# Transformer over graph nodes: edge attention, experts, dense attention, GAT, feed-forward

A Trainium2 kernel in raw Bass, and a series of changes to it. Each change is traced through the code, then its result is given.

`program` loads X into SBUF and passes it through stages, each built from blocks in which every engine has its own instruction stream. Several blocks loop `PAIRS` times over two node groups, u = 0 and 1, and order their engines mostly with one semaphore per u, waited for at j or j + 1. Within the vector engine a `Steps` object counts instructions: `mark` adds an increment, and `done` adds an increment and a wait for the whole count so far. In `gat_stage`, vector takes eight edge keys per partition at a time, gpsimd gathers table rows with indirect DMAs, scalar takes exponentials, and tensor sums one-hot matmuls in three PSUM banks. Semaphores taken through `Space` are cleared when their stage ends, and an all-engine barrier follows.

## The inputs

The reference program's inputs, by name, type and shape:

~~~text
x: float32 [16, 512, 128]
adj: float32 [512, 512]
L0_gnn_W_lin: float32 [128, 128]
L0_gnn_W_val: float32 [128, 128]
L0_gnn_a: float32 [4, 32]
L0_gnn_W_out: float32 [128, 128]
L0_gnn_src: int32 [256]
L0_gnn_dst: int32 [256]
L0_ffn_router_w: float32 [8, 128]
L0_ffn_w1: float32 [8, 341, 128]
L0_ffn_w2: float32 [8, 128, 341]
L0_ffn_w3: float32 [8, 341, 128]
L1_gnn_Wq: float32 [128, 128]
L1_gnn_bq: float32 [128]
L1_gnn_Wk: float32 [128, 128]
L1_gnn_bk: float32 [128]
L1_gnn_Wv: float32 [128, 128]
L1_gnn_bv: float32 [128]
L1_gnn_Wo: float32 [128, 128]
L1_gnn_bo: float32 [128]
L1_gnn_alpha: float32 []
L1_gnn_gamma: float32 []
L1_ffn_W_gat: float32 [128, 16]
L1_ffn_att_src: float32 [4, 4]
L1_ffn_att_dst: float32 [4, 4]
L1_ffn_b_gat: float32 [16]
L1_ffn_ln_gamma: float32 [16]
L1_ffn_ln_beta: float32 [16]
L1_ffn_W1: float32 [4, 128, 256]
L1_ffn_b1: float32 [4, 256]
L1_ffn_W2: float32 [4, 256, 128]
L1_ffn_b2: float32 [4, 128]
L1_ffn_edge_index: int32 [2, 524288]
~~~

## The kernel

This version passes the check below. Parts that the changes do not touch are left out, as marked.

~~~python
from contextlib import ExitStack
import numpy as np
import concourse.bass as bass
from concourse import mybir
ALU = mybir.AluOpType
ACT = mybir.ActivationFunctionType
AX = mybir.AxisListType.X
F32 = mybir.dt.float32
BF16 = mybir.dt.bfloat16
I32 = mybir.dt.int32
P = 128
BATCH, NODES, C = 16, 512, 128
TOKENS = BATCH * NODES
TILES = TOKENS // P
GT = NODES // P
GROUPS = BATCH
PAIRS = GROUPS // 2
LN_EPS = 1e-5
SRC_NODES = TOKENS
class Steps:
    def __init__(self, eng, sem, base=0):
        self.eng, self.sem, self.base, self.n = eng, sem, base, 0
    def mark(self, ins):
        self.n += 1
        ins.then_inc(self.sem, 1)
    def done(self, ins):
        self.n += 1
        ins.then_inc(self.sem, 1)
        self.eng.wait_ge(self.sem, self.base + self.n)
def spread(ap, n):
    return ap.unsqueeze(2).to_broadcast([*ap.shape, n])
class Space:
    def __init__(self, nc, ctx, stage):
        self.nc, self.ctx, self.stage = nc, ctx, stage
        self.taken = []
        ctx.callback(self.release)
    def release(self):
        if self.taken:
            self.nc.clear_and_free_semaphores(self.taken)
            self.nc.all_engine_barrier()
    def sb(self, name, shape, dt=F32):
        return self.ctx.enter_context(self.nc.sbuf_tensor(f"{self.stage}_{name}", shape, dt))
    def ps(self, name, shape, dt=F32):
        return self.ctx.enter_context(self.nc.psum_tensor(f"{self.stage}_{name}", shape, dt))
    def sem(self, name):
        self.taken.append(self.nc.alloc_semaphore(f"{self.stage}_{name}"))
        return self.taken[-1]
    def sems(self, name, n=2):
        return [self.sem(f"{name}{i}") for i in range(n)]
def constants(nc, ctx):
    sp = Space(nc, ctx, "const")
    ident = sp.sb("ident", [P, P])
    ident16 = sp.sb("ident16", [P, P], BF16)
    minus_half = sp.sb("minus_half", [P, GT])
    ones = sp.sb("ones", [P, P])
    cleared, drawn = sp.sem("cleared"), sp.sem("drawn")
    with nc.Block() as block:
        @block.gpsimd
        def _(pool):
            pool.memset(ident[:], 0.0).then_inc(cleared, 1)
            pool.memset(minus_half[:], -0.5)
            pool.memset(ones[:], 1.0)
            pool.wait_ge(cleared, 1)
            pool.affine_select(out=ident[:], in_=ident[:], compare_op=ALU.not_equal, fill=1.0, base=0,
                               pattern=[[-1, P]], channel_multiplier=1).then_inc(drawn, 1)
            pool.wait_ge(drawn, 1)
            pool.tensor_copy(ident16[:], ident[:])
    return {"ident": ident, "ident16": ident16, "minus_half": minus_half, "ones": ones}
def normalise(nc, stage, k, X, xnT, w_small, small, width):
    with ExitStack() as ctx:
        sp = Space(nc, ctx, stage)
        total, mean = sp.sb("total", [P, 2, GT]), sp.sb("mean", [P, 2, GT])
        centred, squares = sp.sb("centred", [P, 2, GT, C]), sp.sb("squares", [P, 2, GT, C])
        sqsum, var, rstd = (sp.sb(n, [P, 2, GT]) for n in ("sqsum", "var", "rstd"))
        xn, xT = sp.sb("xn", [P, 2, GT, C]), sp.sb("xT", [P, 2, NODES])
        psT = sp.ps("psT", [P, 2, 512])
        psS = sp.ps("psS", [P, 2, 512])
        s_link = sp.sem("link")
        s_centred, s_squared, s_var, s_rstd = (sp.sems(n) for n in ("s_centred", "s_squared", "s_var", "s_rstd"))
        s_normed, s_turned, s_xT, s_small, s_kept = (
            sp.sems(n) for n in ("s_normed", "s_turned", "s_xT", "s_small", "s_kept"))
        with nc.Block() as block:
            @block.vector
            def _(dve):
                with dve.Fori(0, PAIRS) as j:
                    link = Steps(dve, s_link, j * 6)
                    for u in range(2):
                        x4 = X[:, bass.ds((2 * j + u) * GT, GT), :]
                        link.done(nc.vector.tensor_reduce(total[:, u], x4, AX, ALU.add))
                        link.done(nc.vector.tensor_scalar(mean[:, u], total[:, u], 1.0 / C, None, ALU.mult))
                        nc.vector.tensor_tensor(centred[:, u], x4, spread(mean[:, u], C),
                                                ALU.subtract).then_inc(s_centred[u], 1)
                    for u in range(2):
                        dve.wait_ge(s_squared[u], j + 1)
                        link.done(nc.vector.tensor_reduce(sqsum[:, u], squares[:, u], AX, ALU.add))
                        nc.vector.tensor_scalar(var[:, u], sqsum[:, u], 1.0 / C, LN_EPS, ALU.mult,
                                                ALU.add).then_inc(s_var[u], 1)
                    for u in range(2):
                        dve.wait_ge(s_rstd[u], j + 1)
                        dve.wait_ge(s_turned[u], j)
                        nc.vector.tensor_tensor(xn[:, u], centred[:, u], spread(rstd[:, u], C),
                                                ALU.mult).then_inc(s_normed[u], 1)
            @block.gpsimd
            def _(pool):
                with pool.Fori(0, PAIRS) as j:
                    for u in range(2):
                        pool.wait_ge(s_centred[u], j + 1)
                        pool.tensor_tensor(squares[:, u], centred[:, u], centred[:, u],
                                           ALU.mult).then_inc(s_squared[u], 1)
                    for u in range(2):
                        pool.wait_ge(s_var[u], j + 1)
                        pool.tensor_tensor(rstd[:, u], var[:, u], k["minus_half"][:],
                                           ALU.pow).then_inc(s_rstd[u], 1)
            @block.tensor
            def _(pe):
                with pe.Fori(0, PAIRS) as j:
                    for u in range(2):
                        pe.wait_ge(s_normed[u], j + 1)
                        pe.wait_ge(s_xT[u], j)
                        for t in range(GT):
                            last = nc.tensor.transpose(psT[:, u, t * P:(t + 1) * P], xn[:, u, t, :], k["ident"][:])
                        last.then_inc(s_turned[u], 1)
                    for u in range(2):
                        if w_small is None:
                            continue
                        pe.wait_ge(s_xT[u], j + 1)
                        pe.wait_ge(s_kept[u], j)
                        for t in range(GT):
                            last = nc.tensor.matmul(psS[:, u, t * width:(t + 1) * width], xT[:, u, t * P:(t + 1) * P],
                                                    w_small, start=True, stop=True)
                        last.then_inc(s_small[u], 1)
            @block.scalar
            def _(act):
                with act.Fori(0, PAIRS) as j:
                    for u in range(2):
                        g = 2 * j + u
                        act.wait_ge(s_turned[u], j + 1)
                        if w_small is not None:
                            act.wait_ge(s_small[u], j)
                            nc.scalar.copy(xT[:, u, :], psT[:, u, :])
                        nc.scalar.copy(xnT[:, bass.ds(g * NODES, NODES)], psT[:, u, :]).then_inc(s_xT[u], 1)
                    for u in range(2):
                        if w_small is None:
                            continue
                        g = 2 * j + u
                        act.wait_ge(s_small[u], j + 1)
                        nc.scalar.copy(small[:, bass.ds(g * GT, GT), :],
                                       psS[:, u, 0:GT * width].rearrange("p (t w) -> p t w", t=GT)).then_inc(s_kept[u], 1)
def top_two(dve, link, sp, logits, rank, d, both, m, n):
    eq, one = sp.sb("eq", [P, TILES, n]), sp.sb("one", [P, TILES, n])
# ... lines 151 to 163 left out
    link.done(dve.tensor_tensor(both[:], both[:], eq[:], ALU.add))
def gates_of(nc, stage, logits, n, eps, gate_parts):
    with ExitStack() as ctx:
        sp = Space(nc, ctx, stage)
# ... lines 168 to 173 left out
            def _(pool):
                pool.iota(rank_i[:], [[-1, n]], base=n, channel_multiplier=0).then_inc(s_rank, 1)
            @block.scalar
            def _(act):
                act.wait_ge(s_d, 1)
                nc.scalar.activation(e[:], d[:], ACT.Exp).then_inc(s_e, 1)
# ... lines 180 to 201 left out
def experts(nc, stage, k, X, xnT, gate_parts, n, cuts, first, second, load, act_func, b2=None):
    w1, w3 = first
    hidden = sum(c for _, c in cuts)
    K = n * len(cuts)
    with ExitStack() as ctx:
# ... lines 207 to 211 left out
        S, T, H = (sp.sb(x, [P, 2, NODES]) for x in ("S", "T", "H"))
# ... lines 213 to 225 left out
        with nc.Block() as block:
            @block.sync
            def _(sp_eng):
                loads = load(sp_eng, s_load)
                sp_eng.wait_ge(s_load, loads)
            @block.gpsimd
            def _(pool):
                pool.memset(picks_f[:], 0.0).then_inc(s_picks0, 1)
                for part in range(3):
                    pool.wait_ge(s_picks0, part + 1)
                    pool.affine_select(out=picks_f[:], in_=picks_f[:], compare_op=ALU.not_equal, fill=1.0,
                                       base=-part * n, pattern=[[-1, n], [0, P]],
                                       channel_multiplier=1).then_inc(s_picks0, 1)
                pool.wait_ge(s_picks0, 4)
                pool.tensor_copy(picks[:], picks_f[:]).then_inc(s_picks, 1)
                with pool.Fori(0, PAIRS) as j:
                    for u in range(2):
                        g = 2 * j + u
                        pool.wait_ge(s_gturn[u], j)
                        pool.tensor_copy(gate_now[:, u], gate_parts[:, bass.ds(g * GT, GT), :, :]
                                         .rearrange("p t a e -> p t (a e)")).then_inc(s_now[u], 1)
# ... lines 247 to 298 left out
            def _(act):
                with act.Fori(0, PAIRS) as j:
                    for u in range(2):
                        at = lambda per, i: j * (2 * per) + max(u * per + i, 0)
                        act.wait_ge(s_gturn[u], j + 1)
                        nc.scalar.copy(gT[:, u, :], psX16[0:3 * n, :]).then_inc(s_gT[u], 1)
                        for i in range(K):
                            e, rows = i // len(cuts), cuts[i % len(cuts)][1]
                            act.wait_ge(s_up, at(K, i + 1))
                            act.wait_ge(s_T, at(K, i - 1))
                            b = act_func[1](i)
                            kw = {"bias": b} if b is not None else {}
                            nc.scalar.activation(S[0:rows, i % 2, :], ps1[0:rows, i % 2, :], act_func[0],
                                                 **kw).then_inc(s_S, 1)
                        act.wait_ge(s_down, at(K, K))
                        nc.scalar.copy(yT[:, u, :], acc[:]).then_inc(s_y[u], 1)
            @block.vector
            def _(dve):
                with dve.Fori(0, PAIRS) as j:
                    for u in range(2):
# ... lines 319 to 333 left out
                        dve.wait_ge(s_yturn[u], j + 1)
                        x4 = X[:, bass.ds(g * GT, GT), :]
                        nc.vector.tensor_tensor(x4, x4, psX[:].rearrange("p (t c) -> p t c", t=GT),
                                                ALU.add).then_inc(s_added[u], 1)
class Loads:
    def __init__(self, pairs):
        self.pairs = pairs
        self.total = 16 * len(pairs)
    def __call__(self, eng, sem):
        for dst, src in self.pairs:
            eng.dma_start(dst, src).then_inc(sem, 16)
        return self.total
def load_now(nc, name, pairs):
    with ExitStack() as ctx:
        sem = Space(nc, ctx, name).sem("loaded")
        block = ctx.enter_context(nc.Block())
        @block.sync
        def _(sp_eng):
            for dst, src in pairs:
                sp_eng.dma_start(dst, src).then_inc(sem, 16)
            sp_eng.wait_ge(sem, 16 * len(pairs))
def moe_stage(nc, k, X, xnT, A):
    E, hid = 8, 341
    cuts = [(0, 128), (128, 128), (256, hid - 256)]
    with ExitStack() as ctx:
        sp = Space(nc, ctx, "moe")
        router = sp.sb("router", [P, E])
        logits = sp.sb("logits", [P, TILES, E])
# ... lines 362 to 369 left out
        for c, (c0, r) in enumerate(cuts):
            pairs.append((w2v[0:r, :, c, :], A["w2T"][:, c0:c0 + r, :].rearrange("e h d -> h e d")))
        experts(nc, "moe_mix", k, X, xnT, parts, E, cuts, (w1, w3), w2, Loads(pairs), (ACT.Silu, lambda i: None))
def edge_attention_stage(nc, k, X, A):
    EDGES, HEADS, DH = 256, 4, 32
    EC = EDGES // P
    with ExitStack() as ctx:
        sp = Space(nc, ctx, "edge")
        W_linT, W_valT, W_outT = (sp.sb(n, [C, C]) for n in ("W_linT", "W_valT", "W_outT"))
        a_blocks = sp.sb("a_blocks", [C, HEADS])
# ... lines 380 to 398 left out
        with nc.Block() as block:
            @block.sync
            def _(eng):
                n = 0
                for dst, src in ((W_linT, A["W_linT"]), (W_valT, A["W_valT"]), (W_outT, A["W_outT"]),
                                 (src_col_i, A["src"].rearrange("(p e) -> p e", e=EC)),
                                 (dst_col_i, A["dst"].rearrange("(p e) -> p e", e=EC)),
                                 (src_row_i, A["src"].unsqueeze(0).to_broadcast([P, EDGES])),
                                 (dst_row_i, A["dst"].unsqueeze(0).to_broadcast([P, EDGES]))):
                    eng.dma_start(dst[:], src).then_inc(s_load, 16)
                    n += 1
                eng.wait_ge(s_zero, 1)
                for h in range(HEADS):
                    eng.dma_start(a_blocks[h * DH:(h + 1) * DH, h:h + 1],
                                  A["a"][h].unsqueeze(1)).then_inc(s_load, 16)
                    n += 1
                eng.wait_ge(s_load, 16 * n)
            loads = 16 * (7 + HEADS)
            @block.gpsimd
            def _(pool):
                pool.iota(node_i[:], [[1, GT]], base=0, channel_multiplier=GT).then_inc(s_iota, 1)
                pool.iota(nodes_i[:], [[1, GT], [GT, P]], base=0, channel_multiplier=0).then_inc(s_iota, 1)
                pool.wait_ge(s_idx, 1)
                for ec in range(EC):
                    pool.indirect_dma_start(out=A0[:, ec:ec + 1], out_offset=None,
                                            in_=A["adj"].rearrange("a (b o) -> (a b) o", o=1),
                                            in_offset=bass.IndirectOffsetOnAxis(ap=place_idx_i[:, ec:ec + 1], axis=0),
                                            ).then_inc(s_A0, 16)
            @block.scalar
            def _(act):
                act.wait_ge(s_Aeps, 1)
                nc.scalar.activation(logA[:], A0[:], ACT.Ln).then_inc(s_log, 1)
            @block.tensor
            def _(pe):
                pe.wait_ge(s_diag, 1)
                for ec in range(EC):
                    last = nc.tensor.matmul(psR[:, ec * P:(ec + 1) * P], k["ones"][:], diag[:, ec, :],
                                            start=True, stop=True)
                last.then_inc(s_row, 1)
# ... lines 438 to 473 left out
        GT_, QV = sp.sb("gathered", [P, 2, 2 * EDGES]), sp.sb("QV", [P, 2, 2 * EDGES])
        L = sp.sb("L", [P, 2, EDGES])
# ... lines 476 to 478 left out
        YT = sp.sb("YT", [P, 2, NODES])
# ... lines 480 to 486 left out
        with ExitStack() as ctx2, nc.Block() as block:
            psC = [ctx2.enter_context(nc.psum_tensor(f"edge_psC{i}", [P, 512], F32)) for i in range(3)]
            wide = [[psC[0], psC[1]], [psC[2], psR]]
            @block.tensor
            def _(pe):
                with pe.Fori(0, PAIRS) as j:
                    for u in range(2):
                        pe.wait_ge(s_normed[u], j + 1)
                        pe.wait_ge(s_YT[u], j)
                        for c in range(GT):
# ... lines 497 to 538 left out
            def _(act):
                with act.Fori(0, PAIRS) as j:
                    for u in range(2):
                        act.wait_ge(s_g[u], j + 1)
                        nc.scalar.copy(GT_[:, u, :], psA[:, u, :]).then_inc(s_GT[u], 1)
                    for u in range(2):
                        act.wait_ge(s_qv[u], j + 1)
                        nc.scalar.copy(QV[:, u, :], psB[:, u, :]).then_inc(s_QV[u], 1)
                    for u in range(2):
                        act.wait_ge(s_z[u], j + 1)
                        nc.scalar.activation(ex[:, u], z[:, u], ACT.Exp).then_inc(s_ex[u], 1)
                    for u in range(2):
                        act.wait_ge(s_y[u], j + 1)
                        nc.scalar.copy(YT[:, u, :], psA[:, u, :]).then_inc(s_YT[u], 1)
            @block.gpsimd
            def _(pool):
                with pool.Fori(0, PAIRS) as j:
                    for u in range(2):
                        pool.wait_ge(s_centred[u], j + 1)
                        pool.tensor_tensor(squares[:, u], centred[:, u], centred[:, u],
                                           ALU.mult).then_inc(s_squared[u], 1)
                    for u in range(2):
                        pool.wait_ge(s_var[u], j + 1)
                        pool.tensor_tensor(rstd[:, u], var[:, u], k["minus_half"][:],
                                           ALU.pow).then_inc(s_rstd[u], 1)
            @block.vector
            def _(dve):
                v = nc.vector
                with dve.Fori(0, PAIRS) as j:
                    link = Steps(dve, s_steps, j * 14)
                    for u in range(2):
                        x4 = X[:, bass.ds((2 * j + u) * GT, GT), :]
                        link.done(v.tensor_reduce(total[:, u], x4, AX, ALU.add))
                        link.done(v.tensor_scalar(mean[:, u], total[:, u], 1.0 / C, None, ALU.mult))
                        v.tensor_tensor(centred[:, u], x4, spread(mean[:, u], C), ALU.subtract).then_inc(s_centred[u], 1)
                    for u in range(2):
                        dve.wait_ge(s_squared[u], j + 1)
                        link.done(v.tensor_reduce(sqsum[:, u], squares[:, u], AX, ALU.add))
                        v.tensor_scalar(var[:, u], sqsum[:, u], 1.0 / C, LN_EPS, ALU.mult, ALU.add).then_inc(s_var[u], 1)
                    for u in range(2):
                        dve.wait_ge(s_rstd[u], j + 1)
                        v.tensor_tensor(xn[:, u], centred[:, u], spread(rstd[:, u], C),
                                        ALU.mult).then_inc(s_normed[u], 1)
                    for u in range(2):
                        dve.wait_ge(s_QV[u], j + 1)
# ... lines 584 to 611 left out
def dense_attention_stage(nc, k, X, xnT, A):
    SCALE = float(np.float32(1.0) / np.sqrt(np.float32(C)))
    with ExitStack() as ctx:
# ... lines 615 to 623 left out
        with ExitStack() as ctx2:
# ... lines 625 to 632 left out
            with nc.Block() as block:
# ... lines 634 to 639 left out
                @block.sync
                def _(eng):
                    for dst, src in loads:
                        eng.dma_start(dst[:], src).then_inc(s_load, 16)
                @block.tensor
                def _(pe):
                    pe.wait_ge(s_load, 16 * len(loads))
                    nc.tensor.matmul(psW[:, 0:C], WvT[:], Wo[:], start=True, stop=True)
                    nc.tensor.matmul(psW[:, C:C + 1], Wo[:], bv[:], start=True, stop=True).then_inc(s_w, 1)
                    pe.wait_ge(s_diag, 1)
                    for c in range(GT):
                        last = nc.tensor.matmul(psK[:, c * P:(c + 1) * P], k["ones"][:], diag[:, c, :], start=True,
                                                stop=True)
                    last.then_inc(s_keep, 1)
                    pe.wait_ge(s_mix, 1)
                    for m in range(GT):
                        if m >= 2:
                            pe.wait_ge(s_out, m - 1)
                        for c in range(GT):
                            last = nc.tensor.transpose(psM[:, m % 2, c * P:(c + 1) * P], mix[:, c, m * P:(m + 1) * P],
                                                       k["ident"][:])
                        last.then_inc(s_turn, 1)
                @block.scalar
                def _(act):
                    for m in range(GT):
                        act.wait_ge(s_turn, m + 1)
                        nc.scalar.copy(mixT[:, m, :], psM[:, m % 2, :]).then_inc(s_out, 1)
                @block.vector
                def _(dve):
# ... lines 669 to 684 left out
                    for c in range(GT):
                        link.mark(v.tensor_scalar(mix[:, c, :], adj[:, c, :], parent[:, c:c + 1], None, ALU.mult))
                    dve.wait_ge(s_link, link.n)
                    for c in range(GT):
                        block_c = mix[:, c, c * P:(c + 1) * P]
# ... lines 690 to 698 left out
        PT = sp.sb("PT", [P, 2, GT, NODES])
# ... lines 700 to 709 left out
        ITEMS = 2 * GT
        with nc.Block() as block:
            @block.gpsimd
            def _(pool):
                with pool.Fori(0, PAIRS) as j:
                    for u in range(2):
                        pool.wait_ge(s_rT[u], j)
                        pool.tensor_copy(xg[:, u, :], xnT[:, bass.ds((2 * j + u) * NODES, NODES)]).then_inc(s_xg[u], 1)
            @block.tensor
            def _(pe):
                mm = nc.tensor.matmul
                with pe.Fori(0, PAIRS) as j:
                    plan = [[(0, s_fT[0], 0), (1, s_fT[1], 0), (2, s_added[0], 0)],
                            [(3, s_added[1], 0), (0, s_QT[0], 1), (1, s_KT[0], 1)]]
                    for u in range(2):
                        pe.wait_ge(s_xg[u], j + 1)
                        for step, (bank, free, more) in enumerate(plan[u]):
                            pe.wait_ge(free, j + more)
                            if step < 2:
                                mm(psG[bank][:], (Wq, Wk)[step][:], xg[:, u, :], start=True,
                                   stop=True).then_inc((s_q, s_k)[step][u], 1)
                            else:
                                for c in range(GT):
# ... lines 733 to 847 left out
LANE = EDGES2 // P
GAT_HEADS, GAT_EXPERTS = 4, 4
HEAD_COLS = GAT_HEADS * GAT_EXPERTS
LAST_NODE = SRC_NODES - 1
KEY_MARK = 1 << 29
NODE_BITS = 13
HCOLS = 8
FEATURES = HEAD_COLS + GAT_HEADS
def edge_keys_stage(nc, k, A, keys, far_count, cell):
    with ExitStack() as ctx:
# ... lines 858 to 864 left out
        LO = sp.sb("LO", [P, 2, HCOLS // 2, P, 2], BF16)
        HI = sp.sb("HI", [P, 2, HCOLS // 2, TILES, 2], BF16)
# ... lines 867 to 876 left out
        with nc.Block() as block:
            @block.sync
            def _(eng):
                eng.dma_start(src[:], edges[0]).then_inc(s_load, 16)
                eng.dma_start(dst[:], edges[1]).then_inc(s_load, 16)
            @block.gpsimd
            def _(pool):
                pool.iota(iota_i[:], [[1, P], [0, 2]], base=0, channel_multiplier=0).then_inc(s_iota, 1)
                pool.wait_ge(s_count, 1)
                pool.partition_all_reduce(most[:], count[:], P, bass.bass_isa.ReduceOp.max).then_inc(s_most, 1)
            @block.tensor
            def _(pe):
                pe.wait_ge(s_zero, 1)
                nc.tensor.matmul(hist[:, 0:TILES], zeros[:], zeros[:, 0:TILES], start=True, stop=False)
                with pe.Fori(0, turns) as j:
                    for u in range(2):
                        pe.wait_ge(s_hot[u], j + 1)
                        for i in range(HCOLS):
                            last = nc.tensor.matmul(hist[:, 0:TILES], LO[:, u, i // 2, :, i % 2], HI[:, u, i // 2, :, i % 2],
                                                    start=False, stop=False)
                        last.then_inc(s_used[u], 1)
                nc.tensor.matmul(hist[:, 0:TILES], zeros[:], zeros[:, 0:TILES], start=False, stop=True).then_inc(s_hist, 1)
# ... lines 899 to 937 left out
def gat_stage(nc, k, X, xnT, A, keys, far_count, cell, parts):
    NH, W = GAT_HEADS, FEATURES
    with ExitStack() as ctx:
# ... lines 941 to 943 left out
        with ExitStack() as ctx2:
# ... lines 945 to 948 left out
            with nc.Block() as block:
                @block.sync
                def _(eng):
                    eng.dma_start(WgT[:], A["W_gatT"]).then_inc(s_load, 16)
                    eng.dma_start(w_node[:, 0:HEAD_COLS], A["W_gat"]).then_inc(s_load, 16)
                    eng.wait_ge(s_zero, 1)
                    for i, name in enumerate(("att_src", "att_dst")):
                        for h in range(NH):
                            eng.dma_start(att[h * NH:(h + 1) * NH, i * NH + h:i * NH + h + 1],
                                          A[name][h].unsqueeze(1)).then_inc(s_load, 16)
                @block.tensor
                def _(pe):
                    pe.wait_ge(s_load, 16 * (2 + 2 * NH))
                    nc.tensor.matmul(psW[:, 0:2 * NH], WgT[:], att[:], start=True, stop=True).then_inc(s_w, 1)
                @block.vector
                def _(dve):
                    nc.vector.memset(att[:], 0.0).then_inc(s_zero, 1)
                    dve.wait_ge(s_w, 1)
                    nc.vector.tensor_copy(w_node[:, HEAD_COLS:], psW[:, 0:2 * NH])
        normalise(nc, "gat_ln", k, X, xnT, w_node[:], node, W + NH)
        src_table = nc.dram_tensor("src_table", [SRC_NODES, W], F32, kind="Internal").ap()
        dst_table = nc.dram_tensor("dst_table", [SRC_NODES, NH], F32, kind="Internal").ap()
# ... lines 971 to 976 left out
        CH = 8
        top8 = sp.sb("top8", [P, 2, CH])
        sidx, didx, part_i, tile_i, low_i, mark_i = (sp.sb(n, [P, 2, CH], I32) for n in (
            "sidx", "didx", "part_i", "tile_i", "low_i", "mark_i"))
        part_f, tile_f, mark_f = (sp.sb(n, [P, 2, CH]) for n in ("part_f", "tile_f", "mark_f"))
        rows, drows = sp.sb("rows", [P, 2, CH, W]), sp.sb("drows", [P, 2, CH, NH])
        z, y, w = (sp.sb(n, [P, 2, CH, NH]) for n in ("z", "y", "w"))
        val = sp.sb("val", [P, 2, CH, W])
        LO, HI = sp.sb("LO", [P, 2, CH, P]), sp.sb("HI", [P, 2, CH, TILES])
        spreadv = sp.sb("spreadv", [P, 4, W, TILES])
        zeros = sp.sb("zeros", [P, 512])
        ps = [sp.ps(f"acc{i}", [P, 512]) for i in range(3)]
        FB = 512 // TILES
        cutsf = [(0, FB), (FB, 2 * FB), (2 * FB, W)]
        (s_table, s_most, s_bound, s_last, s_iota, s_link, s_loop, s_zero, s_sum, s_mat) = (sp.sem(n) for n in (
            "table", "most", "bound", "last", "iota", "link", "loop", "zero", "sum", "mat"))
        s_idx, s_rows, s_z, s_w, s_val, s_used = (sp.sems(n) for n in ("idx", "rows", "z", "w", "val", "used"))
        s_packed = sp.sem("packed")
        s_tick = sp.sems("tick")
        tick = sp.sb("tick", [P, 2])
        STEPS = 2 * 20
        with nc.Block() as block:
            @block.sync
            def _(eng):
                tv = lambda t, n: t.rearrange("(b p c) f -> p b c f", p=P, c=GT)
                eng.wait_ge(s_packed, 2)
                eng.dma_start(tv(src_table, W), src_rows[:].rearrange("p (b c) f -> p b c f", c=GT)).then_inc(s_table, 16)
                eng.dma_start(tv(dst_table, NH), dst_rows[:].rearrange("p (b c) f -> p b c f", c=GT)).then_inc(s_table, 16)
                eng.wait_ge(s_table, 32)
                eng.dma_start(last_row[:], src_table[LAST_NODE:LAST_NODE + 1, :].to_broadcast([P, W])).then_inc(s_last, 16)
            @block.gpsimd
            def _(pool):
                pool.iota(iota_i[:], [[1, P]], base=0, channel_multiplier=0).then_inc(s_iota, 1)
                pool.wait_ge(s_most, 1)
                pool.partition_all_reduce(bound[:], most[:], P, bass.bass_isa.ReduceOp.max).then_inc(s_bound, 1)
                pool.wait_ge(s_table, 32)
                turns = pool.value_load(cell[0:1, 0:1], min_val=1, max_val=LANE // (2 * CH))
                with pool.Fori(0, turns) as j:
                    for u in range(2):
                        pool.wait_ge(s_idx[u], j + 1)
                        pool.wait_ge(s_val[u], j)
                        pool.wait_ge(s_tick[u], j)
                        pool.tensor_tensor(tick[:, u:u + 1], k["ones"][:, 0:1], k["ones"][:, 0:1], ALU.mult).then_inc(s_tick[u], 1)
                        for i in range(CH):
                            pool.indirect_dma_start(out=rows[:, u, i, :], out_offset=None, in_=src_table,
                                                    in_offset=bass.IndirectOffsetOnAxis(ap=sidx[:, u, i:i + 1], axis=0)
                                                    ).then_inc(s_rows[u], 16)
                            pool.indirect_dma_start(out=drows[:, u, i, :], out_offset=None, in_=dst_table,
                                                    in_offset=bass.IndirectOffsetOnAxis(ap=didx[:, u, i:i + 1], axis=0)
                                                    ).then_inc(s_rows[u], 16)
            @block.scalar
            def _(act):
                turns = act.value_load(cell[0:1, 0:1], min_val=1, max_val=LANE // (2 * CH))
                with act.Fori(0, turns) as j:
                    for u in range(2):
                        act.wait_ge(s_z[u], j + 1)
                        nc.scalar.activation(w[:, u], z[:, u], ACT.Exp).then_inc(s_w[u], 1)
            @block.tensor
            def _(pe):
                mm = nc.tensor.matmul
                pe.wait_ge(s_zero, 1)
                for b, (f0, f1) in enumerate(cutsf):
                    mm(ps[b][:, 0:(f1 - f0) * TILES], zeros[:, 0:P], zeros[:, 0:(f1 - f0) * TILES], start=True, stop=False)
                turns = pe.value_load(cell[0:1, 0:1], min_val=1, max_val=LANE // (2 * CH))
                with pe.Fori(0, turns) as j:
                    for u in range(2):
                        for i in range(CH):
                            pe.wait_ge(s_mat, j * (2 * CH) + u * CH + i + 1)
                            for b, (f0, f1) in enumerate(cutsf):
                                last = mm(ps[b][:, 0:(f1 - f0) * TILES], LO[:, u, i, :],
                                          spreadv[:, i % 4, f0:f1, :].rearrange("p f t -> p (f t)"), start=False, stop=False)
                            last.then_inc(s_used[u], 1)
                for b, (f0, f1) in enumerate(cutsf):
                    last = mm(ps[b][:, 0:(f1 - f0) * TILES], zeros[:, 0:P], zeros[:, 0:(f1 - f0) * TILES], start=False, stop=True)
                last.then_inc(s_sum, 1)
            @block.vector
            def _(dve):
                v = nc.vector
                link = Steps(dve, s_link)
                v.tensor_copy(src_rows[:], node[:, :, 0:W]).then_inc(s_packed, 1)
                v.tensor_copy(dst_rows[:], node[:, :, W:W + NH]).then_inc(s_packed, 1)
                v.memset(zeros[:], 0.0).then_inc(s_zero, 1)
                v.tensor_reduce(most[:], node[:, :, HEAD_COLS:W].rearrange("p t h -> p h t"), AX, ALU.max).then_inc(s_most, 1)
                dve.wait_ge(s_iota, 1)
                v.tensor_copy(iota[:], iota_i[:])
                link.done(v.tensor_scalar(iota1[:], iota_i[:, 0:TILES], 1.0, None, ALU.add))
                dve.wait_ge(s_bound, 1)
                turns = dve.value_load(cell[0:1, 0:1], min_val=1, max_val=LANE // (2 * CH))
                with dve.Fori(0, turns) as j:
                    step = Steps(dve, s_loop, j * STEPS)
                    for u in range(2):
                        t8 = top8[:, u].bitcast(I32)
                        step.done(v.max(out=top8[:, u], in_=keys[:]))
                        step.mark(v.tensor_scalar(mark_i[:, u], t8, 29, None, ALU.logical_shift_right))
                        step.mark(v.match_replace(out=keys[:], in_to_replace=top8[:, u], in_values=keys[:], imm_value=0.0))
                        v.tensor_scalar(didx[:, u], t8, NODE_BITS, SRC_NODES - 1, ALU.logical_shift_right, ALU.bitwise_and)
                        v.tensor_scalar(sidx[:, u], t8, SRC_NODES - 1, None, ALU.bitwise_and).then_inc(s_idx[u], 1)
                        v.tensor_scalar(part_i[:, u], t8, NODE_BITS + 2, P - 1, ALU.logical_shift_right, ALU.bitwise_and)
                        step.done(v.tensor_scalar(low_i[:, u], t8, NODE_BITS, GT - 1, ALU.logical_shift_right, ALU.bitwise_and))
                        step.done(v.tensor_scalar(tile_i[:, u], t8, NODE_BITS + 9, BATCH - 1, ALU.logical_shift_right, ALU.bitwise_and))
                        step.mark(v.tensor_copy(part_f[:, u], part_i[:, u]))
                        step.mark(v.tensor_copy(mark_f[:, u], mark_i[:, u]))
                        step.done(v.scalar_tensor_tensor(tile_f[:, u], tile_i[:, u], float(GT), low_i[:, u], ALU.mult, ALU.add))
                        step.done(v.scalar_tensor_tensor(tile_f[:, u], tile_f[:, u], 1.0, mark_f[:, u], ALU.add, ALU.mult))
                        dve.wait_ge(s_used[u], j * CH)
                        step.mark(v.tensor_tensor(LO[:, u], iota[:].unsqueeze(1).to_broadcast([P, CH, P]),
                                                  spread(part_f[:, u], P), ALU.is_equal))
                        step.mark(v.tensor_tensor(HI[:, u], iota1[:].unsqueeze(1).to_broadcast([P, CH, TILES]),
                                                  spread(tile_f[:, u], TILES), ALU.is_equal))
                    for u in range(2):
                        dve.wait_ge(s_rows[u], j * (32 * CH) + 32 * CH)
                        step.mark(v.tensor_tensor(z[:, u], rows[:, u, :, HEAD_COLS:W], drows[:, u], ALU.add))
                        step.done(v.tensor_tensor(y[:, u], drows[:, u], bound[:].unsqueeze(1).to_broadcast([P, CH, NH]), ALU.add))
                        step.mark(v.scalar_tensor_tensor(z[:, u], z[:, u], 0.2, z[:, u], ALU.mult, ALU.max))
                        step.done(v.scalar_tensor_tensor(y[:, u], y[:, u], 0.2, y[:, u], ALU.mult, ALU.max))
                        v.tensor_tensor(z[:, u], z[:, u], y[:, u], ALU.subtract).then_inc(s_z[u], 1)
                    for u in range(2):
                        dve.wait_ge(s_w[u], j + 1)
                        step.mark(v.tensor_copy(val[:, u, :, HEAD_COLS:W], w[:, u]))
                        for h in range(NH):
                            cols = slice(h * NH, (h + 1) * NH)
                            ins = v.tensor_tensor(val[:, u, :, cols], rows[:, u, :, cols],
                                                  w[:, u, :, h:h + 1].to_broadcast([P, CH, NH]), ALU.mult)
                            step.mark(ins)
                        dve.wait_ge(s_loop, step.base + step.n)
                        v.tensor_copy(y[:, u], w[:, u]).then_inc(s_val[u], 1)
                        for i in range(CH):
# ... lines 1104 to 1124 left out
        with nc.Block() as block:
            @block.sync
            def _(eng):
                eng.wait_ge(s_last, 16)
                for dst, name in ((b_gat, "b_gat"), (gamma, "ln_gamma"), (beta, "ln_beta")):
                    eng.dma_start(dst[:], A[name].unsqueeze(0).to_broadcast([P, HEAD_COLS])).then_inc(f_load, 16)
            @block.scalar
            def _(act):
                act.wait_ge(f_z, 1)
                nc.scalar.activation(eown[:], own[:], ACT.Exp)
                nc.scalar.activation(efar[:], far[:], ACT.Exp).then_inc(f_e, 1)
            @block.gpsimd
            def _(pool):
                pool.memset(half[:], -0.5).then_inc(f_r, 1)
                pool.wait_ge(f_r, 1)
                pool.wait_ge(f_var, 1)
                pool.tensor_tensor(r64[:], v64[:], half[:], ALU.pow).then_inc(f_r, 1)
            @block.vector
            def _(dve):
                v = nc.vector
                L = Steps(dve, f_link)
# ... lines 1146 to 1170 left out
                for h in range(NH):
                    c = slice(h * NH, (h + 1) * NH)
                    L.mark(v.tensor_tensor(tmp[:, :, c], agg[:, :, c], spread(dens[:, :, h], NH), ALU.mult))
                dve.wait_ge(f_link, L.n)
                do(v.tensor_tensor(agg[:], tmp[:], rows3(b_gat[:]), ALU.add))
# ... lines 1176 to 1187 left out
        gates_of(nc, "gat_gate", scores[:], GAT_EXPERTS, 0.0, parts)
def second_ffn_stage(nc, k, X, xnT, A, parts):
    E, hid = GAT_EXPERTS, 2 * C
    cuts = [(0, P), (P, P)]
    with ExitStack() as ctx:
        sp = Space(nc, ctx, "ffn")
        w1 = sp.sb("w1", [P, E * hid])
        w2 = sp.sb("w2", [P, E * len(cuts), C])
        b1 = sp.sb("b1", [P, E * len(cuts)])
        b2, rest = sp.sb("b2", [3 * E, C]), sp.sb("rest", [3 * E, 2, C])
        b2_parts = sp.sb("b2_parts", [3 * E, 3, C], BF16)
        load_now(nc, "ffn_b2", [(b2[part * E:(part + 1) * E, :], A["b2"]) for part in range(3)])
        s_split = sp.sem("split")
        with nc.Block() as block:
            @block.vector
            def _(dve):
                v = nc.vector
                link = Steps(dve, s_split)
                link.done(v.tensor_copy(b2_parts[:, 0, :], b2[:]))
                link.done(v.tensor_tensor(rest[:, 0, :], b2[:], b2_parts[:, 0, :], ALU.subtract))
                link.done(v.tensor_copy(b2_parts[:, 1, :], rest[:, 0, :]))
                link.done(v.tensor_tensor(rest[:, 1, :], rest[:, 0, :], b2_parts[:, 1, :], ALU.subtract))
                v.tensor_copy(b2_parts[:, 2, :], rest[:, 1, :])
        pairs = [(w1[:].rearrange("c (e h) -> c e h", e=E), A["W1"].rearrange("e c h -> c e h")),
                 (w2[:], A["W2"].rearrange("e (k p) c -> p (e k) c", p=P)),
                 (b1[:], A["b1"])]
        experts(nc, "ffn_mix", k, X, xnT, parts, E, cuts, (w1, None), w2, Loads(pairs),
                (ACT.Gelu, lambda i: b1[:, i:i + 1]), b2=b2_parts)
def program(nc, A, out):
    rows = lambda ap: ap.rearrange("(b p c) d -> p b c d", p=P, c=GT)
    with ExitStack() as ctx:
        k = constants(nc, ctx)
        sp = Space(nc, ctx, "all")
        X = sp.sb("X", [P, TILES, C])
        x4 = X[:].rearrange("p (b c) d -> p b c d", c=GT)
        load_now(nc, "x_in", [(x4, rows(A["x"]))])
        edge_attention_stage(nc, k, X, A)
        xnT = sp.sb("xnT", [C, TOKENS])
        moe_stage(nc, k, X, xnT, A)
        dense_attention_stage(nc, k, X, xnT, A)
        parts = sp.sb("gate_parts", [P, TILES, 3, GAT_EXPERTS], BF16)
        with ExitStack() as ctx2:
            s2 = Space(nc, ctx2, "graph")
            keys, far_count, cell = s2.sb("keys", [P, LANE]), s2.sb("far_count", [P, TILES]), s2.sb("cell", [P, 1], I32)
            edge_keys_stage(nc, k, A, keys, far_count, cell)
# ... lines 1233 to 1235 left out
def kernel(**inputs):
    import concourse.bacc as bacc
    from concourse.bass_utils import run_bass_kernel_spmd
    def plain(name):
        return np.ascontiguousarray(inputs[name])
# ... lines 1241 to 1259 left out
    A = {n: nc.dram_tensor(f"in_{n}", a.shape, mybir.dt.from_np(a.dtype), kind="ExternalInput").ap()
         for n, a in arrays.items()}
    out = nc.dram_tensor("out_x", (TOKENS, C), F32, kind="ExternalOutput").ap()
# ... lines 1263 to 1266 left out
~~~

## The check

Each version is built for the chip and then run in the instruction-level simulator with its race detector on. The run must end, and the outputs must be finite and agree with the reference within bounds. A version can fail by a data race (a PSUM bank conflict among them), a semaphore race, a deadlock, NaN or inf, wrong values, a read of memory that it has not written, or a refusal by the build. The simulator fills memory that was never written with NaN and refuses most reads of bytes that still belong to an earlier tile.

## Change 1, to the kernel above

This one passes the check and is taken as given; a later change starts from it.

~~~diff
--- before.py
+++ after.py
@@ -1015,8 +1015,6 @@
                     for u in range(2):
                         pool.wait_ge(s_idx[u], j + 1)
                         pool.wait_ge(s_val[u], j)
-                        pool.wait_ge(s_tick[u], j)
-                        pool.tensor_tensor(tick[:, u:u + 1], k["ones"][:, 0:1], k["ones"][:, 0:1], ALU.mult).then_inc(s_tick[u], 1)
                         for i in range(CH):
                             pool.indirect_dma_start(out=rows[:, u, i, :], out_offset=None, in_=src_table,
                                                     in_offset=bass.IndirectOffsetOnAxis(ap=sidx[:, u, i:i + 1], axis=0)
~~~

## Change 2, to the kernel above

~~~diff
--- before.py
+++ after.py
@@ -1072,6 +1072,7 @@
                         v.tensor_scalar(didx[:, u], t8, NODE_BITS, SRC_NODES - 1, ALU.logical_shift_right, ALU.bitwise_and)
                         v.tensor_scalar(sidx[:, u], t8, SRC_NODES - 1, None, ALU.bitwise_and).then_inc(s_idx[u], 1)
                         v.tensor_scalar(part_i[:, u], t8, NODE_BITS + 2, P - 1, ALU.logical_shift_right, ALU.bitwise_and)
+                        v.tensor_scalar(mark_i[:, u], t8, 29, None, ALU.logical_shift_right)
                         step.done(v.tensor_scalar(low_i[:, u], t8, NODE_BITS, GT - 1, ALU.logical_shift_right, ALU.bitwise_and))
                         step.done(v.tensor_scalar(tile_i[:, u], t8, NODE_BITS + 9, BATCH - 1, ALU.logical_shift_right, ALU.bitwise_and))
                         step.mark(v.tensor_copy(part_f[:, u], part_i[:, u]))
~~~

The change adds, after the write of part_i[:, u], a second and uncounted shift of t8 into mark_i[:, u], beside the counted one that stays. Two things are to be checked: whether the two writes of mark_i[:, u] are ordered with no semaphore wait between them, and whether the second has finished before the copy into mark_f[:, u] reads it.

`step.mark` attaches an increment and no wait; `step.done` attaches both. For u = 0, `step.done(v.max(out=top8[:, u], in_=keys[:]))` waits for 40j + 1. The counted shift into `mark_i[:, u]` then raises `s_loop` to 40j + 2 when it completes, and `match_replace` raises it to 40j + 3. The writes of `didx`, `sidx` and `part_i` follow, none with a wait on `s_loop`. The added shift then writes the same eight columns of `mark_i[:, u]`. The last threshold that vector has waited for is still 40j + 1, one short of the first shift's count, so no wait orders the second write after the first. The race detector reports the pair.

The copy into `mark_f[:, u]` is step 7. Before it, `low_i` waits for 40j + 4 and `tile_i` for 40j + 5, both issued after the added shift on the in-order queue, so that read is covered, as it is for the uncounted `part_i`.

Only the simulator's rule is broken. Both shifts read the same `t8`, which `match_replace` leaves alone, so a chip would store identical bits.

Verdict: it fails with a data race.

Result: the version failed with a data race.

~~~text
RaceCondition: Single-core race (core 0)
WRITE(gat_mark_i) without proper synchronization with prior op WRITE(gat_mark_i) which is DVE instruction #3055, but this WRITE is only synchronized with DVE instructions through #3054.
Prior Instruction I-3535 : DVE TensorScalarPtr wait:S[gat_loop]>=R[DVE_tmp_3532] out=[dt.int32@gat_mark_i_set:[[16, 128], [1, 8]]] in=[dt.int32@gat_top8_set:[[16, 128], [1, 8]], 29] op0=AluOpType.logical_shift_right reverse0=False op1=AluOpType.bypass reverse1=False apply_transpose=False is_tensor_scalar_addr=False is_scalar_tensor_tensor=False is_tensor_tensor_scan=False negate_second_output=False  update:S[gat_loop]++1
[cut]
~~~

## Change 3, on top of change 1

~~~diff
--- before.py
+++ after.py
@@ -992,9 +992,7 @@
             "table", "most", "bound", "last", "iota", "link", "loop", "zero", "sum", "mat"))
         s_idx, s_rows, s_z, s_w, s_val, s_used = (sp.sems(n) for n in ("idx", "rows", "z", "w", "val", "used"))
         s_packed = sp.sem("packed")
-        s_tick = sp.sems("tick")
-        tick = sp.sb("tick", [P, 2])
-        STEPS = 2 * 20
+        STEPS = 2 * 19
         with nc.Block() as block:
             @block.sync
             def _(eng):
@@ -1065,11 +1063,11 @@
                     for u in range(2):
                         t8 = top8[:, u].bitcast(I32)
                         step.done(v.max(out=top8[:, u], in_=keys[:]))
-                        step.mark(v.tensor_scalar(mark_i[:, u], t8, 29, None, ALU.logical_shift_right))
                         step.mark(v.match_replace(out=keys[:], in_to_replace=top8[:, u], in_values=keys[:], imm_value=0.0))
                         v.tensor_scalar(didx[:, u], t8, NODE_BITS, SRC_NODES - 1, ALU.logical_shift_right, ALU.bitwise_and)
                         v.tensor_scalar(sidx[:, u], t8, SRC_NODES - 1, None, ALU.bitwise_and).then_inc(s_idx[u], 1)
                         v.tensor_scalar(part_i[:, u], t8, NODE_BITS + 2, P - 1, ALU.logical_shift_right, ALU.bitwise_and)
+                        v.tensor_scalar(mark_i[:, u], t8, 29, None, ALU.logical_shift_right)
                         step.done(v.tensor_scalar(low_i[:, u], t8, NODE_BITS, GT - 1, ALU.logical_shift_right, ALU.bitwise_and))
                         step.done(v.tensor_scalar(tile_i[:, u], t8, NODE_BITS + 9, BATCH - 1, ALU.logical_shift_right, ALU.bitwise_and))
                         step.mark(v.tensor_copy(part_f[:, u], part_i[:, u]))
~~~

The change deletes s_tick and tick, moves the shift into mark_i[:, u] to after part_i[:, u] without an increment, and sets STEPS to 2 * 19. Two things are to be checked: whether s_loop rises by exactly STEPS in each turn, and whether the write of mark_i[:, u] has finished before the copy into mark_f[:, u] reads it.

In the version it starts from, each u counts 11 steps in the first loop, 4 in the second and 5 in the third, so two u give 40, equal to `2 * 20`. Without the counted shift the first loop has ten: `max`, `match_replace`, `low_i`, `tile_i`, `part_f`, `mark_f`, two for `tile_f`, `LO` and `HI`. That is 19 per u and 38 per turn, equal to `STEPS = 2 * 19`. `Steps(dve, s_loop, j * STEPS)` therefore starts turn j exactly where turn j - 1 left `s_loop`, and every threshold is the true count.

The uncounted shift into `mark_i[:, u]` now stands between `part_i` and `low_i`. `step.done` on `low_i` waits for that later instruction, and `tile_i` waits again, before the copy into `mark_f[:, u]`. The Trainium skill's page "VectorE: DVE Perf Modes" says that a semaphore or one intervening DVE op removes the stale same-engine read; here `low_i`, `tile_i` and the copy into `part_f[:, u]`, with two waits, stand between the shift and that copy on the in-order queue. `mark_i[:, u]` is written once per turn, and the previous turn's copy from it is counted and waited for at `tile_f`.

Verdict: it passes the check.

Result: the version passed the check.

## Change 4, to the kernel above

~~~diff
--- before.py
+++ after.py
@@ -27,6 +27,10 @@
         self.n += 1
         ins.then_inc(self.sem, 1)
         self.eng.wait_ge(self.sem, self.base + self.n)
+def credit(eng, *counts):
+    for sems, n in counts:
+        for sem in sems:
+            eng.sem_inc(sem, n)
 def spread(ap, n):
     return ap.unsqueeze(2).to_broadcast([*ap.shape, n])
 class Space:
@@ -80,12 +84,16 @@
         s_normed, s_turned, s_xT, s_small, s_kept = (
             sp.sems(n) for n in ("s_normed", "s_turned", "s_xT", "s_small", "s_kept"))
         with nc.Block() as block:
+            @block.sync
+            def _(eng):
+                credit(eng, ((s_link,), 6), (s_centred + s_squared + s_var + s_rstd, 1),
+                       (s_normed + s_turned + s_xT + s_small + s_kept, 1))
             @block.vector
             def _(dve):
-                with dve.Fori(0, PAIRS) as j:
+                with dve.Fori(1, PAIRS + 1) as j:
                     link = Steps(dve, s_link, j * 6)
                     for u in range(2):
-                        x4 = X[:, bass.ds((2 * j + u) * GT, GT), :]
+                        x4 = X[:, bass.ds((2 * (j - 1) + u) * GT, GT), :]
                         link.done(nc.vector.tensor_reduce(total[:, u], x4, AX, ALU.add))
                         link.done(nc.vector.tensor_scalar(mean[:, u], total[:, u], 1.0 / C, None, ALU.mult))
                         nc.vector.tensor_tensor(centred[:, u], x4, spread(mean[:, u], C),
@@ -102,7 +110,7 @@
                                                 ALU.mult).then_inc(s_normed[u], 1)
             @block.gpsimd
             def _(pool):
-                with pool.Fori(0, PAIRS) as j:
+                with pool.Fori(1, PAIRS + 1) as j:
                     for u in range(2):
                         pool.wait_ge(s_centred[u], j + 1)
                         pool.tensor_tensor(squares[:, u], centred[:, u], centred[:, u],
~~~

The change has the sync engine credit normalise's semaphores with one turn's counts, and makes its vector and gpsimd loops count from 1. Two things are to be checked: whether the tensor and scalar waits on s_normed and s_turned pass only after that turn's xn and psT are written, and whether each vector and gpsimd threshold equals the credit plus the work it needs.

The credit sets `s_normed[u]` and `s_turned[u]` to 1 with no work done, while the tensor and scalar loops still run `Fori(0, PAIRS)`. At j = 0 scalar's `act.wait_ge(s_turned[u], j + 1)` asks for 1, which the credit alone supplies; tensor's own increment after four transposes would be the second count. Scalar then copies from `psT[:, u, :]` with no line ordering it after those transposes.

`edge_attention_stage` ran earlier; its scalar copies read 512 columns of `psA` and of `psB` for each u, and with three `psC` and `psR` that makes 2 + 2 + 3 + 1 = 8 banks, all that PSUM has. Until a transpose writes `psT`, its bytes still belong to such a tensor, and the simulator refuses the copy. Tensor's `pe.wait_ge(s_normed[u], j + 1)` opens the same way onto `xn` before vector has written it, so the transposes have no valid input either.

The vector and gpsimd thresholds are consistent: at j = 1 they ask `s_squared`, `s_rstd`, `s_centred` and `s_var` for 2, credit plus one, and `s_link` starts from 6. On a chip, `xnT` could take old PSUM contents.

Verdict: it reads memory that it has not written, or goes out of bounds.

Result: the version read memory that it had not written, or went out of bounds.

~~~text
RuntimeError: Attempt to read data for psum tensor moe_ln_psT (id: 7) accessed memory that's potentially conflicting with
  - edge_psR (line 48, 
~~~
